# A change to a kernel

A Trainium2 kernel in Tile. Each change is traced through the code before it is run; then its result is given, and at the end why.

## The kernel

This version passes the check below.

~~~python
from contextlib import ExitStack
import concourse.bass as bass
import concourse.tile as tile
from concourse import mybir
from concourse.masks import make_identity
from concourse._compat import with_exitstack
F32 = mybir.dt.float32
I32 = mybir.dt.int32
BF16 = mybir.dt.bfloat16
F16 = mybir.dt.float16
U16 = mybir.dt.uint16
AF = mybir.ActivationFunctionType
ALU = mybir.AluOpType
AX = mybir.AxisListType
P = 128
N_HEADS = 32
GROUP = 64
LN_EPS = 1e-5
RMS_EPS = 2.0**-23
MASKED = -3.0e38
XS = 2048.0
PS = 32768.0
F16_SAFE = 60000.0
@with_exitstack
def macaron_block(
    ctx: ExitStack,
    tc: tile.TileContext,
    x: bass.AP,
    wq_t: bass.AP,
    wk_t: bass.AP,
    wv_t: bass.AP,
    wo_t: bass.AP,
    w_gate_up: bass.AP,
    w_proj: bass.AP,
    out: bass.AP,
):
    nc = tc.nc
    B, T, D = x.shape
    FF = w_proj.shape[1]
    TB, DC, FC = T // P, D // P, FF // P
    DK = D // N_HEADS
    HJ = N_HEADS // DC
    VC = 2 * DK + 1
    const = ctx.enter_context(tc.tile_pool(name="const", bufs=1))
    wpool = ctx.enter_context(tc.tile_pool(name="weights", bufs=1))
    xpool = ctx.enter_context(tc.tile_pool(name="x", bufs=3 * TB))
    xspool = ctx.enter_context(tc.tile_pool(name="xs", bufs=1))
    hpool = ctx.enter_context(tc.tile_pool(name="h", bufs=FC))
    work = ctx.enter_context(tc.tile_pool(name="work", bufs=2))
    small = ctx.enter_context(tc.tile_pool(name="small", bufs=4))
    dram = ctx.enter_context(tc.tile_pool(name="dram", bufs=2, space=bass.MemoryType.DRAM))
    ps_mm = ctx.enter_context(tc.tile_pool(name="ps_mm", bufs=4, space=bass.MemoryType.PSUM))
    ident = const.tile([P, P], F32, name="ident")
    make_identity(nc, ident)
    ones = const.tile([P, P], F32, name="ones")
    nc.vector.memset(ones, 1.0)
    mhalf = const.tile([P, TB], F32, name="mhalf")
    nc.vector.memset(mhalf, -0.5)
    window = const.tile([P, 2 * P], F32, name="window")
    nc.gpsimd.memset(window, 0.0)
    nc.gpsimd.affine_select(
        out=window, in_=window, compare_op=ALU.is_ge, fill=MASKED,
        base=P, pattern=[[-1, 2 * P]], channel_multiplier=1,
    )
    nc.gpsimd.affine_select(
        out=window, in_=window, compare_op=ALU.is_ge, fill=MASKED,
        base=0, pattern=[[1, 2 * P]], channel_multiplier=-1,
    )
    v_hl = [const.tile([P, TB, HJ, VC], F16, name=f"v_hl{n}") for n in range(2)]
    for v in v_hl:
        nc.gpsimd.memset(v, 1.0)
    last_table = [None]
    def table(ins):
        if last_table[0] is not None:
            tc.add_manual_dep(
                ins.ins, last_table[0].name,
                mybir.DependencyInfo(mybir.DependencyClass.NoSync, mybir.DependencyReason.DATA),
                reason="table order",
            )
        last_table[0] = ins.ins
    def pow2_floor(dst, src, lim):
        nc.vector.tensor_scalar(dst, src, 2.0**-lim, 2.0**lim, ALU.max, ALU.min)
        nc.vector.tensor_scalar(
            dst.bitcast(I32), dst.bitcast(I32), 0x7F800000, None, ALU.bitwise_and
        )
    xts = {}
    def load_x(b):
        xts[b] = []
        for t in range(TB):
            xt = xpool.tile([P, D], F32, tag="x", name=f"x_{b}_{t}")
            nc.sync.dma_start(xt, x[b, t * P : (t + 1) * P, :])
            xts[b].append(xt)
    wguT = wpool.tile([P, FC, 2 * DC, P], BF16, name="wguT")
    wpT = wpool.tile([P, FC, D], BF16, name="wpT")
    hs_scale = const.tile([P, FC], F32, name="hs_scale")
    hs_inv = const.tile([P, FC], F32, name="hs_inv")
    up_scale = const.tile([P, FC], F32, name="up_scale")
    def quantise(stage, src, name):
        n0, n1 = src.shape[1], src.shape[2]
        ng = n0 * n1 // GROUP
        wf = stage.tile([P, n0, n1], F32, tag="wf", name=f"wf_{name}")
        nc.sync.dma_start(wf, src)
        wa = stage.tile([P, n0, n1], BF16, tag="wa", name=f"wa_{name}")
        nc.scalar.activation(wa, wf, AF.Abs)
        sign = stage.tile([P, n0, n1], BF16, tag="sign", name=f"sign_{name}")
        nc.scalar.activation(sign, wf, AF.Sign)
        def grouped(t):
            return t.rearrange("p a b -> p (a b)").rearrange("p (g e) -> p g e", e=GROUP)
        def spread(t):
            return t.unsqueeze(2).to_broadcast([P, ng, GROUP])
        ssum = small.tile([P, ng], F32, tag="q_sum", name=f"qsum_{name}")
        nc.vector.tensor_reduce(ssum, grouped(wa), AX.X, ALU.add)
        sc = small.tile([P, ng], BF16, tag="q_sc", name=f"qsc_{name}")
        nc.vector.tensor_scalar(sc, ssum, 1.0 / GROUP, 1e-8, ALU.mult, ALU.max)
        limit = small.tile([P, ng], F32, tag="q_lim", name=f"qlim_{name}")
        nc.vector.tensor_scalar(limit, sc, 257.0 / 512.0, None, ALU.mult)
        what = stage.tile([P, n0, n1], BF16, tag="what", name=f"what_{name}")
        nc.vector.tensor_tensor(grouped(what), grouped(wa), spread(limit), ALU.is_gt)
        nc.gpsimd.tensor_tensor(grouped(what), grouped(what), spread(sc), ALU.mult)
        wt = stage.tile([P, n0, n1], BF16, tag="wt", name=f"wt_{name}")
        nc.vector.tensor_tensor(wt, what, wa, ALU.subtract)
        nc.vector.tensor_tensor(wt, wa, wt, ALU.add)
        nc.vector.tensor_tensor(wt, wt, sign, ALU.mult)
        return sc, wt.rearrange("p a b -> p (a b)")
    def quantise_gate_up(stage, c):
        src = w_gate_up.rearrange("(i c p) d -> c p i d", i=2, p=P)[c]
        sc, wt = quantise(stage, src, f"gu{c}")
        nc.sync.dma_start_transpose(wguT[:, c], wt)
        top = small.tile([P, 2], F32, tag="q_top", name=f"qtop_{c}")
        nc.vector.tensor_reduce(top, sc.rearrange("p (i g) -> p i g", i=2), AX.X, ALU.max)
        col = slice(c, c + 1)
        bound = small.tile([P, 1], F32, tag="q_bnd", name=f"qbnd_{c}")
        nc.vector.scalar_tensor_tensor(
            bound, top[:, 0:1], 666.0 * 666.0 / F16_SAFE, top[:, 1:2], ALU.mult, ALU.mult
        )
        nc.vector.reciprocal(bound, bound)
        pow2_floor(hs_scale[:, col], bound, 60)
        nc.vector.reciprocal(hs_inv[:, col], hs_scale[:, col])
        nc.vector.tensor_scalar(up_scale[:, col], hs_scale[:, col], 1.0 / XS, None, ALU.mult)
    def quantise_proj(stage, u):
        src = w_proj.rearrange("(i p) h -> p i h", p=P)[:, :, 2 * P * u : 2 * P * (u + 1)]
        sc, wt = quantise(stage, src, f"p{u}")
        wtT = stage.tile([P, DC, 2, P], BF16, tag="q_T", name=f"qT_{u}")
        nc.sync.dma_start_transpose(wtT.rearrange("p i k d -> p (i k) d"), wt)
        for k in range(2):
            c = 2 * u + k
            nc.vector.tensor_scalar(
                wpT[:, c, :].rearrange("p (i d) -> p i d", d=P), wtT[:, :, k, :],
                hs_inv[:, c : c + 1], None, ALU.mult,
            )
    qkv_scale = const.tile([P, 3], F32, name="qkv_scale")
    exp_scale = const.tile([P, 1], F32, name="exp_scale")
    v_inv = const.tile([P, 1], F32, name="v_inv")
    def attention_scales(stage):
        top = small.tile([P, 3], F32, tag="a_top", name="a_top")
        for n, src in enumerate((wq_t, wk_t, wv_t)):
            half = small.tile([P, 2], F32, tag="a_half", name=f"a_half_{n}")
            for i in range(2):
                w = stage.tile([P, 2, D], F32, tag="wf", name=f"aw_{n}_{i}")
                nc.sync.dma_start(w, src[2 * i : 2 * i + 2].rearrange("j p c f -> p j (c f)"))
                nc.vector.tensor_reduce(
                    half[:, i : i + 1], w.rearrange("p a b -> p (a b)"), AX.X, ALU.max,
                    apply_absolute_value=True,
                )
            nc.vector.tensor_reduce(top[:, n : n + 1], half, AX.X, ALU.max)
        pt = ps_mm.tile([P, P], F32, tag="mm", name="a_pt")
        nc.tensor.transpose(pt[:3, :], top, ident)
        s = small.tile([P, 1], F32, tag="a_s", name="a_s")
        nc.vector.tensor_reduce(s[:3], pt[:3, :], AX.X, ALU.max)
        nc.vector.tensor_scalar(s[:3], s[:3], D / F16_SAFE, 2.0**-40, ALU.mult, ALU.max)
        nc.vector.reciprocal(s[:3], s[:3])
        pow2_floor(s[:3], s[:3], 40)
        diag = small.tile([P, 3], F32, tag="a_diag", name="a_diag")
        nc.vector.tensor_scalar(diag[:3], ident[:3, :3], s[:3], None, ALU.mult)
        pb = ps_mm.tile([P, 3], F32, tag="mm", name="a_pb")
        nc.tensor.matmul(pb, ones[:3, :], diag[:3], start=True, stop=True)
        nc.vector.tensor_copy(qkv_scale, pb)
        ab = small.tile([P, 1], F32, tag="a_ab", name="a_ab")
        nc.vector.tensor_tensor(ab, qkv_scale[:, 0:1], qkv_scale[:, 1:2], ALU.mult)
        nc.vector.tensor_scalar(ab, ab, -(float(DK) ** 0.5), None, ALU.mult)
        nc.vector.reciprocal(exp_scale, ab)
        nc.vector.reciprocal(v_inv, qkv_scale[:, 2:3])
    def inv_sqrt(dst, src):
        nc.gpsimd.tensor_tensor(dst, src, mhalf[:, : src.shape[1]], ALU.pow)
    def norm_stats(xt, name, scale):
        n = len(xt)
        mv = small.tile([P, n, 2], F32, tag="mv", name=f"mv_{name}")
        for t in range(n):
            st = small.tile([P, 6], F32, tag="st", name=f"st_{name}_{t}")
            nc.vector.bn_stats(st, xt[t])
            nc.vector.bn_aggr(mv[:, t, :], st)
        rstd = small.tile([P, n], F32, tag="rstd", name=f"rstd_{name}")
        nc.vector.tensor_scalar(rstd, mv[:, :, 1], LN_EPS, None, ALU.add)
        inv_sqrt(rstd, rstd)
        if scale != 1.0:
            nc.vector.tensor_scalar(rstd, rstd, scale, None, ALU.mult)
        return mv, rstd
    def normalise(xt, mv, rstd, t, name):
        xn = work.tile([P, D], F32, tag="xn", name=f"xn_{name}")
        nc.vector.tensor_scalar(
            xn, xt, mv[:, t, 0:1], rstd[:, t : t + 1], ALU.subtract, ALU.mult
        )
        return xn
    def split_block(xs, xn, t, name):
        xh = work.tile([P, 2, D], F16, tag="xh", name=f"xh_{name}")
        nc.scalar.copy(xh[:, 0], xn)
        nc.vector.tensor_tensor(xh[:, 1], xn, xh[:, 0], ALU.subtract)
        nc.sync.dma_start_transpose(xs[:, t], xh.rearrange("p s d -> p (s d)"))
    def norm_split(b, name, pool, again=False):
        xs = pool.tile([P, TB, 2 * DC, P], F16, tag="xs", name=f"xs_{name}", bufs=1)
        if again:
            for t in range(TB):
                xt = work.tile([P, D], F32, tag="xin", name=f"xin_{name}_{t}")
                nc.sync.dma_start(xt, x[b, t * P : (t + 1) * P, :])
                mv, rstd = norm_stats([xt], f"{name}_{t}", XS)
                split_block(xs, normalise(xt, mv, rstd, 0, f"{name}_{t}"), t, f"{name}_{t}")
        else:
            mv, rstd = norm_stats(xts[b], name, XS)
            for t in range(TB):
                xn = normalise(xts[b][t], mv, rstd, t, f"{name}_{t}")
                split_block(xs, xn, t, f"{name}_{t}")
        return xs
    def norm_full(b):
        mv, rstd = norm_stats(xts[b], f"b{b}", 1.0)
        xs = xspool.tile([P, DC, T], F32, tag="xsf", name=f"xs_b{b}")
        for t in range(TB):
            xn = normalise(xts[b][t], mv, rstd, t, f"b{b}_{t}")
            pt = ps_mm.tile([P, DC, P], F32, tag="mm", name=f"ptn_b{b}_{t}")
            for c in range(DC):
                nc.tensor.transpose(pt[:, c, :], xn[:, c * P : (c + 1) * P], ident)
            nc.scalar.copy(xs[:, :, t * P : (t + 1) * P], pt)
        return xs
    class Hidden:
        def __init__(self, b, kind, xs, pool, bufs=FC):
            self.b, self.name, self.xs = b, f"{kind}{b}", xs
            self.pool, self.bufs = pool, bufs
            self.sumsq = pool.tile([P, T], F32, tag="ss", name=f"ss_{self.name}", bufs=1)
            self.h = {}
        def matmuls(self, c, i):
            ps = ps_mm.tile([P, TB, P], F32, tag="mm", name=f"gu_{self.name}_{c}_{i}")
            for k in range(DC):
                for s in range(2):
                    nc.tensor.matmul(
                        ps, wguT[:, c, i * DC + k, :], self.xs[:, :, s * DC + k, :],
                        start=(k == 0 and s == 0), stop=(k == DC - 1 and s == 1),
                    )
            return ps.rearrange("p t c -> p (t c)")
        def gate(self, c):
            ps = self.matmuls(c, 0)
            self.hf = work.tile([P, T], F32, tag="hf", name=f"hf_{self.name}_{c}", bufs=3)
            table(nc.scalar.activation(self.hf, ps, AF.Silu, scale=1.0 / XS))
        def up(self, c):
            ps = self.matmuls(c, 1)
            hf = self.hf
            nc.vector.scalar_tensor_tensor(
                hf, ps, up_scale[:, c : c + 1], hf, ALU.mult, ALU.mult
            )
            ht = self.pool.tile(
                [P, 2, T], F16, tag="h", name=f"hs_{self.name}_{c}", bufs=self.bufs
            )
            nc.scalar.copy(ht[:, 0], hf)
            nc.gpsimd.tensor_tensor(ht[:, 1], hf, ht[:, 0], ALU.subtract)
            inv = hs_inv[:, c : c + 1]
            if c == 0:
                nc.scalar.activation(self.sumsq, hf, AF.Square, scale=inv)
            else:
                sq = work.tile([P, T], F32, tag="sq", name=f"sq_{self.name}_{c}", bufs=1)
                nc.scalar.activation(sq, hf, AF.Square, scale=inv)
                nc.gpsimd.tensor_tensor(self.sumsq, self.sumsq, sq, ALU.add)
            self.h[c] = ht
        def project(self, ps, t, c):
            for s in range(2):
                nc.tensor.matmul(
                    ps, self.h[c][:, s, t * P : (t + 1) * P], wpT[:, c, :],
                    start=(c == 0 and s == 0), stop=(c == FC - 1 and s == 1),
                )
        def rms(self):
            ms = ps_mm.tile([P, TB], F32, tag="mm", name=f"ms_{self.name}")
            for t in range(TB):
                nc.tensor.matmul(
                    ms[:, t : t + 1], self.sumsq[:, t * P : (t + 1) * P], ones[:, 0:1],
                    start=True, stop=True,
                )
            half = small.tile([P, TB], F32, tag="half", name=f"rms_{self.name}")
            nc.vector.tensor_scalar(half, ms, 1.0 / FF, RMS_EPS, ALU.mult, ALU.add)
            inv_sqrt(half, half)
            nc.vector.tensor_scalar(half, half, 0.5, None, ALU.mult)
            self.half = half
        def add(self, ps, t):
            xt = xts[self.b][t]
            nc.vector.scalar_tensor_tensor(
                xt, ps, self.half[:, t : t + 1], xt, ALU.mult, ALU.add
            )
    def second_half(hidden, kind, prepare=None):
        b = hidden.b
        if kind == "a" and b not in xts:
            load_x(b)
        hidden.rms()
        if prepare:
            prepare()
        for t in range(TB):
            ps = ps_mm.tile([P, D], F32, tag="mm", name=f"o_{hidden.name}_{t}")
            for c in range(FC):
                hidden.project(ps, t, c)
                if c == FC - 1:
                    hidden.add(ps, t)
                    if kind == "c":
                        nc.sync.dma_start(out[b, t * P : (t + 1) * P, :], xts[b][t])
                if c % 4 == 3:
                    yield
        if kind == "c":
            xts.pop(b)
    ready = {}
    def prepare(kind, b):
        ready[kind, b] = norm_split(b, f"{kind}{b}", xspool, again=kind == "a")
    def ffn(kind, b, then=None):
        hidden = Hidden(b, kind, ready.pop((kind, b)), hpool)
        for c in range(FC):
            hidden.gate(c)
            yield
            hidden.up(c)
            yield
        yield from second_half(hidden, kind, then)
    xsf, wts, qk = {}, {}, {}
    def load_weights(b, j):
        w = {}
        for n, src in (("q", wq_t), ("k", wk_t), ("v", wv_t)):
            w[n] = attn.tile([P, DC, P], F32, tag=f"w{n}", name=f"w{n}_{b}_{j}")
            nc.sync.dma_start(w[n], src[j])
        w["o"] = attn.tile([P, D], F32, tag="wo", name=f"wo_{b}_{j}", bufs=2)
        nc.sync.dma_start(w["o"], wo_t[j * P : (j + 1) * P, :])
        wts[b, j] = w
    def project_q(b, j):
        load_weights(b, j)
        qk[b, j] = [attn.tile([P, 2, 2, T], F16, tag="qkt", name=f"qkt_{b}_{j}")]
        project_one(b, j, 0)
    def project_one(b, j, i):
        terms = qk[b, j][0]
        ps = ps_mm.tile([P, T], F32, tag="mm", name=f"{'qk'[i]}_{b}_{j}")
        for k in range(DC):
            nc.tensor.matmul(
                ps, wts[b, j]["qk"[i]][:, k, :], xsf[b][:, k, :],
                start=(k == 0), stop=(k == DC - 1),
            )
        sc = qkv_scale[:, i : i + 1]
        nc.scalar.activation(terms[:, i, 0], ps, AF.Copy, scale=sc)
        nc.vector.scalar_tensor_tensor(
            terms[:, i, 1], ps, sc, terms[:, i, 0], ALU.mult, ALU.subtract
        )
    def project_k(b, j):
        project_one(b, j, 1)
        (terms,) = qk[b, j]
        scratch = dram.tile([2, 2, P, T], F16, tag="qk", name=f"qkd_{b}_{j}")
        nc.sync.dma_start(scratch.rearrange("i s p t -> p i s t"), terms)
        st = []
        for i in range(2):
            s = attn.tile([P, DC, T], F16, tag=f"st{i}", name=f"st{i}_{b}_{j}", bufs=2)
            rows = s.rearrange("(g r) a t -> r g a t", r=4)
            for r in range(4):
                term = r // 2 if i == 0 else r % 2
                nc.sync.dma_start(
                    rows[r], scratch[i, term].rearrange("(g a) t -> g a t", a=4)
                )
            st.append(s)
        qk[b, j] = st
    def project_v(b, j):
        ps = ps_mm.tile([P, TB, P], F32, tag="mm", name=f"v_{b}_{j}")
        for t in range(TB):
            for k in range(DC):
                nc.tensor.matmul(
                    ps[:, t, :], xsf[b][:, k, t * P : (t + 1) * P], wts[b, j]["v"][:, k, :],
                    start=(k == 0), stop=(k == DC - 1),
                )
        v = v_hl[j % 2].rearrange("p t h c -> p (t h) c")
        psv = ps.rearrange("p t (h d) -> p (t h) d", d=DK)
        sc = qkv_scale[:, 2:3]
        nc.scalar.activation(v[:, :, 0:DK], psv, AF.Copy, scale=sc)
        nc.vector.scalar_tensor_tensor(
            v[:, :, DK : 2 * DK], psv, sc, v[:, :, 0:DK], ALU.mult, ALU.subtract
        )
    class Pair:
        def __init__(self, b, j, t):
            self.b, self.j, self.t = b, j, t
            self.n = 2 if t else 1
            self.uid = f"{b}_{j}_{t}"
            self.pr, self.low, self.pT = [], [], []
        def scores(self, half):
            t, n = self.t, self.n
            N = n * P
            keys = slice((t + 1 - n) * P, (t + 1) * P)
            rows = slice(t * P, (t + 1) * P)
            qs, ks = qk[self.b, self.j]
            uid = f"{self.uid}_{half}"
            sc = ps_sc.tile([P, 4, 2 * P], F32, tag="sc", name=f"sc_{uid}")
            for pp in range(2):
                for i in range(2):
                    r = slice(64 * i, 64 * i + 64)
                    nc.tensor.matmul(
                        sc[:, 2 * i + pp, :N], qs[r, 2 * half + pp, rows],
                        ks[r, 2 * half + pp, keys], start=True, stop=True,
                    )
            pr = attn.tile([P, 4, N], F32, tag="pr", name=f"pr_{uid}", bufs=2)
            low = small.tile([P, 4], F32, tag="low", name=f"low_{uid}")
            for m in range(4):
                nc.vector.tensor_tensor_reduce(
                    out=pr[:, m], in0=sc[:, m, :N], in1=window[:, (2 - n) * P :],
                    scale=exp_scale, scalar=3.4e38, op0=ALU.add, op1=ALU.min,
                    accum_out=low[:, m : m + 1],
                )
            self.pr.append(pr)
            self.low.append(low)
        def exponentials(self):
            n, N = self.n, self.n * P
            for pr, low in zip(self.pr, self.low):
                for m in range(4):
                    table(
                        nc.scalar.activation(
                            pr[:, m], pr[:, m], AF.Exp, bias=low[:, m : m + 1], scale=-1.0
                        )
                    )
            for half, pr in enumerate(self.pr):
                uid = f"{self.uid}_{half}"
                hl = attn.tile([P, 2, 4, N], F16, tag="hl", name=f"hl_{uid}", bufs=2)
                nc.scalar.activation(hl[:, 0], pr, AF.Copy, scale=PS)
                nc.vector.scalar_tensor_tensor(
                    hl[:, 1], pr, PS, hl[:, 0], ALU.mult, ALU.subtract
                )
                pT = attn.tile([P, 2, 4, n, P], F16, tag="pT", name=f"pT_{uid}", bufs=2)
                nc.sync.dma_start_transpose(
                    pT.rearrange("p s m n r -> p (s m n) r"),
                    hl.rearrange("p s m c -> p (s m c)"),
                )
                self.pT.append(pT)
        def weighted(self, half):
            t, n = self.t, self.n
            if half == 0:
                self.av = ps_av.tile([P, HJ, VC], F32, tag="av", name=f"av_{self.uid}")
            pT, v = self.pT[half], v_hl[self.j % 2]
            for pp in range(2):
                for i in range(2):
                    h = (2 * half + pp) * 2 + i
                    for s in range(2):
                        for m in range(n):
                            nc.tensor.matmul(
                                self.av[:, h, :], pT[:, s, 2 * i + pp, m, :],
                                v[:, t + 1 - n + m, h, :],
                                start=(s == 0 and m == 0), stop=(s == 1 and m == n - 1),
                            )
        def combine(self):
            av = self.av
            rden = small.tile([P, HJ], F32, tag="rden", name=f"rden_{self.uid}")
            nc.vector.reciprocal(rden, av[:, :, 2 * DK])
            o = attn.tile([P, HJ, DK], F32, tag="o", name=f"o_{self.uid}", bufs=2)
            nc.vector.tensor_reduce(
                o, av[:, :, 0 : 2 * DK].rearrange("p h (s d) -> p h d s", d=DK), AX.X, ALU.add
            )
            nc.vector.scalar_tensor_tensor(
                o, o, v_inv, rden.unsqueeze(2).to_broadcast([P, HJ, DK]), ALU.mult, ALU.mult
            )
            self.o = o
        def turn(self):
            pt = ps_mm.tile([P, P], F32, tag="mm", name=f"pto_{self.uid}")
            nc.tensor.transpose(pt, self.o.rearrange("p h d -> p (h d)"), ident)
            self.oT = attn.tile([P, P], F32, tag="oT", name=f"oT_{self.uid}", bufs=2)
            nc.scalar.copy(self.oT, pt)
        def finish(self):
            xt = xts[self.b][self.t]
            ps = ps_mm.tile([P, D], F32, tag="mm", name=f"wo_{self.uid}")
            nc.tensor.matmul(ps, self.oT, wts[self.b, self.j]["o"], start=True, stop=True)
            nc.vector.tensor_tensor(xt, ps, xt, ALU.add)
    for b in range(2):
        load_x(b)
    with (
        tc.tile_pool(name="stage", bufs=2) as stage,
        tc.tile_pool(name="ps_acc", bufs=4, space=bass.MemoryType.PSUM) as ps_acc,
    ):
        first = [
            Hidden(0, "a", norm_split(0, "a0", stage), stage, 5),
            Hidden(1, "a", norm_split(1, "a1", xspool), hpool),
        ]
        acc = [ps_acc.tile([P, D], F32, tag="acc", name=f"o_a0_{t}") for t in range(TB)]
        def project_first(c):
            for t in range(TB):
                first[0].project(acc[t], t, c)
        for c in range(FC):
            quantise_gate_up(stage, c)
            if c % 2 == 1:
                quantise_proj(stage, c // 2)
            first[0].gate(c)
            first[0].up(c)
            if c >= 3:
                project_first(c - 3)
            first[1].gate(c)
            first[1].up(c)
        attention_scales(stage)
        for c in range(FC - 3, FC):
            project_first(c)
        first[0].rms()
        for t in range(TB):
            first[0].add(acc[t], t)
    attn = ctx.enter_context(tc.tile_pool(name="attn", bufs=1))
    ps_sc = ctx.enter_context(tc.tile_pool(name="ps_sc", bufs=1, space=bass.MemoryType.PSUM))
    ps_av = ctx.enter_context(tc.tile_pool(name="ps_av", bufs=2, space=bass.MemoryType.PSUM))
    def attend(b):
        xsf[b] = norm_full(b)
    rest = second_half(first[1], "a", lambda: prepare("a", 2))
    next(rest)
    attend(0)
    next(rest)
    next(rest)
    project_q(0, 0)
    next(rest)
    project_k(0, 0)
    next(rest)
    project_v(0, 0)
    for _ in rest:
        pass
    EIGHTH = FC // 2
    def stream():
        yield from ffn("a", 2)
        yield from ffn("c", 0, lambda: prepare("a", 3))
        for b in range(2, B - 1):
            yield from ffn("a", b + 1, lambda b=b: prepare("c", b - 1))
            yield from ffn("c", b - 1, (lambda b=b: prepare("a", b + 2)) if b + 2 < B else None)
        yield from ffn("c", B - 2)
    def shares(b):
        if b == 0:
            return [4] * 8 + [1] * 8
        if b == 1:
            return [3, 3, 2] + [5] * 6 + [2] + [2, 2, 3, 3, 3, 3]
        if b == B - 2:
            return [8] * 4 + [4] * 4 + [8] * 4 + [2] * 4
        if b == B - 1:
            return [3, 3, 2] + [4] * 8 + [2] * 4 + [0]
        return [8] * 4 + [4] * 4 + [8] * 4 + [4] * 4
    def extra(b, n):
        j, k = n // TB + 1, n % TB
        if j < DC:
            return [project_q, project_k, project_v][k : k + 1], b, j
        if b + 1 < B:
            return [project_q, project_k, project_v][k : k + 1], b + 1, 0
        return [], b, j
    ffns = stream()
    old, older = None, None
    for b in range(B):
        for n, share in enumerate(shares(b)):
            pair = Pair(b, n // TB, n % TB)
            fs, pb, pj = extra(b, n)
            steps = [
                (lambda o=older: o and o.finish()),
                (lambda: pair.scores(0)),
                (lambda: pair.scores(1)),
                (lambda o=old: (pair.exponentials(), o and o.weighted(0))),
                (lambda o=old: o and (o.weighted(1), o.combine())),
                (lambda: [f(pb, pj) for f in fs]),
                (lambda o=old: o and o.turn()),
            ]
            if b + 1 < B and n == 11:
                steps[5] = lambda: attend(b + 1)
            done = 0
            for i, step in enumerate(steps):
                upto = (share * (i + 1) + len(steps) - 1) // len(steps)
                while done < upto:
                    next(ffns, None)
                    done += 1
                step()
            older, old = old, pair
            if n == 1 and b in (1, B - 1):
                prepare("c", b - 1)
    older.finish()
    old.weighted(0)
    old.weighted(1)
    old.combine()
    next(ffns, None)
    old.turn()
    next(ffns, None)
    old.finish()
    prepare("c", B - 1)
    for _ in ffns:
        pass
    for _ in ffn("c", B - 1):
        pass
def kernel(L0_attn_x, L0_attn_Wq, L0_attn_Wk, L0_attn_Wv, L0_attn_Wo, L0_ffn_w_gate_up, L0_ffn_w_proj):
    import numpy as np
    import concourse.bacc as bacc
    from concourse.bass_utils import run_bass_kernel_spmd
    def blocks(w):
        return w.reshape(4, P, 4, P).transpose(0, 3, 2, 1)
    def paired(w):
        w = np.asarray(w)
        return w.reshape(4, 4, 2, 16, w.shape[1]).transpose(0, 2, 3, 1, 4).reshape(w.shape)
    nc = bacc.Bacc("TRN2", target_bir_lowering=False, num_devices=1)
    arrays = {
        "x_dram": L0_attn_x,
        "wq_t_dram": blocks(paired(L0_attn_Wq)),
        "wk_t_dram": blocks(paired(L0_attn_Wk)),
        "wv_t_dram": blocks(np.asarray(L0_attn_Wv)),
        "wo_t_dram": np.asarray(L0_attn_Wo).T,
        "w_gate_up_dram": L0_ffn_w_gate_up,
        "w_proj_dram": L0_ffn_w_proj,
    }
    arrays = {name: np.ascontiguousarray(a) for name, a in arrays.items()}
    args = [
        nc.dram_tensor(name, a.shape, mybir.dt.from_np(a.dtype), kind="ExternalInput").ap()
        for name, a in arrays.items()
    ]
    args.append(nc.dram_tensor("out_dram", arrays["x_dram"].shape, F32, kind="ExternalOutput").ap())
    with tile.TileContext(nc) as tc:
        macaron_block(tc, *args)
    r = run_bass_kernel_spmd(nc, [arrays], core_ids=[0])
    return r.results[0]["out_dram"]
~~~

## The check

Each version is built for the chip and then run in the instruction-level simulator with its race detector on. The run must end, and the outputs must be finite and agree with the reference within bounds. A version can fail by a data race, a semaphore race, a deadlock, NaN or inf, wrong values, a read of memory that it has not written, or a refusal by the build. The simulator fills memory that was never written with NaN and refuses most reads of bytes that still belong to an earlier tile. Tile gives a tile its slot at its first write; tiles of one tag take their slots in the order in which the code first writes them, while other ready work may be reordered; a deadlock over slots is found when the kernel is built.

## Change 1, to the kernel above

~~~diff
--- before.py
+++ after.py
@@ -43,17 +43,20 @@
     VC = 2 * DK + 1
     const = ctx.enter_context(tc.tile_pool(name="const", bufs=1))
     wpool = ctx.enter_context(tc.tile_pool(name="weights", bufs=1))
-    xpool = ctx.enter_context(tc.tile_pool(name="x", bufs=3 * TB))
+    xpool = ctx.enter_context(tc.tile_pool(name="x", bufs=2 * TB))
     xspool = ctx.enter_context(tc.tile_pool(name="xs", bufs=1))
     hpool = ctx.enter_context(tc.tile_pool(name="h", bufs=FC))
     work = ctx.enter_context(tc.tile_pool(name="work", bufs=2))
     small = ctx.enter_context(tc.tile_pool(name="small", bufs=4))
     dram = ctx.enter_context(tc.tile_pool(name="dram", bufs=2, space=bass.MemoryType.DRAM))
     ps_mm = ctx.enter_context(tc.tile_pool(name="ps_mm", bufs=4, space=bass.MemoryType.PSUM))
+    ps_x = ps_mm
     ident = const.tile([P, P], F32, name="ident")
     make_identity(nc, ident)
     ones = const.tile([P, P], F32, name="ones")
     nc.vector.memset(ones, 1.0)
+    ones16 = const.tile([P, 1], BF16, name="ones16")
+    nc.vector.memset(ones16, 1.0)
     mhalf = const.tile([P, TB], F32, name="mhalf")
     nc.vector.memset(mhalf, -0.5)
     window = const.tile([P, 2 * P], F32, name="window")
@@ -84,11 +87,15 @@
             dst.bitcast(I32), dst.bitcast(I32), 0x7F800000, None, ALU.bitwise_and
         )
     xts = {}
-    def load_x(b):
+    after_a = {b: dram.tile([T, D], F32, tag=f"xa{b}", name=f"xa_{b}", bufs=1) for b in range(B)}
+    after_b = {b: dram.tile([T, D], F32, tag=f"xb{b}", name=f"xb_{b}", bufs=1) for b in range(B)}
+    def block(src, t):
+        return src[t * P : (t + 1) * P, :]
+    def load_row(b, src):
         xts[b] = []
         for t in range(TB):
             xt = xpool.tile([P, D], F32, tag="x", name=f"x_{b}_{t}")
-            nc.sync.dma_start(xt, x[b, t * P : (t + 1) * P, :])
+            nc.sync.dma_start(xt, block(src, t))
             xts[b].append(xt)
     wguT = wpool.tile([P, FC, 2 * DC, P], BF16, name="wguT")
     wpT = wpool.tile([P, FC, D], BF16, name="wpT")
@@ -144,9 +151,9 @@
         nc.sync.dma_start_transpose(wtT.rearrange("p i k d -> p (i k) d"), wt)
         for k in range(2):
             c = 2 * u + k
-            nc.vector.tensor_scalar(
-                wpT[:, c, :].rearrange("p (i d) -> p i d", d=P), wtT[:, :, k, :],
-                hs_inv[:, c : c + 1], None, ALU.mult,
+            nc.scalar.activation(
+                wpT[:, c, :].rearrange("p (i d) -> p i d", d=P), wtT[:, :, k, :], AF.Copy,
+                scale=hs_inv[:, c : c + 1],
             )
     qkv_scale = const.tile([P, 3], F32, name="qkv_scale")
     exp_scale = const.tile([P, 1], F32, name="exp_scale")
@@ -190,10 +197,8 @@
             nc.vector.bn_stats(st, xt[t])
             nc.vector.bn_aggr(mv[:, t, :], st)
         rstd = small.tile([P, n], F32, tag="rstd", name=f"rstd_{name}")
-        nc.vector.tensor_scalar(rstd, mv[:, :, 1], LN_EPS, None, ALU.add)
+        nc.vector.tensor_scalar(rstd, mv[:, :, 1], LN_EPS, scale**-2, ALU.add, ALU.mult)
         inv_sqrt(rstd, rstd)
-        if scale != 1.0:
-            nc.vector.tensor_scalar(rstd, rstd, scale, None, ALU.mult)
         return mv, rstd
     def normalise(xt, mv, rstd, t, name):
         xn = work.tile([P, D], F32, tag="xn", name=f"xn_{name}")
@@ -201,31 +206,36 @@
             xn, xt, mv[:, t, 0:1], rstd[:, t : t + 1], ALU.subtract, ALU.mult
         )
         return xn
-    def split_block(xs, xn, t, name):
+    def split_block(xs, xn, t, name, lo_engine=None):
         xh = work.tile([P, 2, D], F16, tag="xh", name=f"xh_{name}")
         nc.scalar.copy(xh[:, 0], xn)
-        nc.vector.tensor_tensor(xh[:, 1], xn, xh[:, 0], ALU.subtract)
+        (lo_engine or nc.vector).tensor_tensor(xh[:, 1], xn, xh[:, 0], ALU.subtract)
         nc.sync.dma_start_transpose(xs[:, t], xh.rearrange("p s d -> p (s d)"))
-    def norm_split(b, name, pool, again=False):
-        xs = pool.tile([P, TB, 2 * DC, P], F16, tag="xs", name=f"xs_{name}", bufs=1)
-        if again:
-            for t in range(TB):
-                xt = work.tile([P, D], F32, tag="xin", name=f"xin_{name}_{t}")
-                nc.sync.dma_start(xt, x[b, t * P : (t + 1) * P, :])
-                mv, rstd = norm_stats([xt], f"{name}_{t}", XS)
-                split_block(xs, normalise(xt, mv, rstd, 0, f"{name}_{t}"), t, f"{name}_{t}")
-        else:
-            mv, rstd = norm_stats(xts[b], name, XS)
-            for t in range(TB):
-                xn = normalise(xts[b][t], mv, rstd, t, f"{name}_{t}")
-                split_block(xs, xn, t, f"{name}_{t}")
+    def split_tile(pool, name):
+        return pool.tile([P, TB, 2 * DC, P], F16, tag="xs", name=f"xs_{name}", bufs=1)
+    def norm_block(xs, xt, t, name):
+        mv, rstd = norm_stats([xt], f"{name}_{t}", XS)
+        split_block(xs, normalise(xt, mv, rstd, 0, f"{name}_{t}"), t, f"{name}_{t}")
+    def norm_split(name, src):
+        xs = split_tile(xspool, name)
+        for t in range(TB):
+            xt = work.tile([P, D], F32, tag="xt", name=f"xin_{name}_{t}")
+            nc.sync.dma_start(xt, block(src, t))
+            norm_block(xs, xt, t, name)
+        return xs
+    def norm_first(tiles, name, pool):
+        xs = split_tile(pool, name)
+        mv, rstd = norm_stats(tiles, name, XS)
+        for t in range(TB):
+            xn = normalise(tiles[t], mv, rstd, t, f"{name}_{t}")
+            split_block(xs, xn, t, f"{name}_{t}", nc.gpsimd if t % 2 else nc.vector)
         return xs
     def norm_full(b):
         mv, rstd = norm_stats(xts[b], f"b{b}", 1.0)
         xs = xspool.tile([P, DC, T], F32, tag="xsf", name=f"xs_b{b}")
         for t in range(TB):
             xn = normalise(xts[b][t], mv, rstd, t, f"b{b}_{t}")
-            pt = ps_mm.tile([P, DC, P], F32, tag="mm", name=f"ptn_b{b}_{t}")
+            pt = ps_x.tile([P, DC, P], F32, tag="mm", name=f"ptn_b{b}_{t}")
             for c in range(DC):
                 nc.tensor.transpose(pt[:, c, :], xn[:, c * P : (c + 1) * P], ident)
             nc.scalar.copy(xs[:, :, t * P : (t + 1) * P], pt)
@@ -274,53 +284,67 @@
                     ps, self.h[c][:, s, t * P : (t + 1) * P], wpT[:, c, :],
                     start=(c == 0 and s == 0), stop=(c == FC - 1 and s == 1),
                 )
+        def squares(self):
+            ss = self.sumsq
+            s12 = work.tile([P, 2, T], BF16, tag="sq", name=f"s12_{self.name}", bufs=1)
+            s3 = work.tile([P, T], BF16, tag="s3", name=f"s3_{self.name}", bufs=1)
+            nc.scalar.copy(s12[:, 0], ss)
+            nc.gpsimd.tensor_tensor(ss, ss, s12[:, 0], ALU.subtract)
+            nc.scalar.copy(s12[:, 1], ss)
+            nc.gpsimd.tensor_tensor(s3, ss, s12[:, 1], ALU.subtract)
+            self.terms = [s12[:, 0], s12[:, 1], s3]
         def rms(self):
-            ms = ps_mm.tile([P, TB], F32, tag="mm", name=f"ms_{self.name}")
+            ms = ps_x.tile([P, TB], F32, tag="mm", name=f"ms_{self.name}")
             for t in range(TB):
-                nc.tensor.matmul(
-                    ms[:, t : t + 1], self.sumsq[:, t * P : (t + 1) * P], ones[:, 0:1],
-                    start=True, stop=True,
-                )
+                for n, term in enumerate(self.terms):
+                    nc.tensor.matmul(
+                        ms[:, t : t + 1], term[:, t * P : (t + 1) * P], ones16,
+                        start=(n == 0), stop=(n == 2),
+                    )
             half = small.tile([P, TB], F32, tag="half", name=f"rms_{self.name}")
             nc.vector.tensor_scalar(half, ms, 1.0 / FF, RMS_EPS, ALU.mult, ALU.add)
             inv_sqrt(half, half)
             nc.vector.tensor_scalar(half, half, 0.5, None, ALU.mult)
             self.half = half
-        def add(self, ps, t):
-            xt = xts[self.b][t]
+        def add(self, ps, t, xt):
             nc.vector.scalar_tensor_tensor(
                 xt, ps, self.half[:, t : t + 1], xt, ALU.mult, ALU.add
             )
-    def second_half(hidden, kind, prepare=None):
+    ready, finished = {}, set()
+    def source(kind, b):
+        return x[b] if kind == "a" else after_b[b]
+    def second_half(hidden, kind, ahead=None):
         b = hidden.b
-        if kind == "a" and b not in xts:
-            load_x(b)
-        hidden.rms()
-        if prepare:
-            prepare()
+        hidden.squares()
         for t in range(TB):
+            if kind == "c" and b == B - 1:
+                xt = xts[b][t]
+            else:
+                xt = work.tile([P, D], F32, tag="xt", name=f"xt_{hidden.name}_{t}")
+                nc.sync.dma_start(xt, block(source(kind, b), t))
             ps = ps_mm.tile([P, D], F32, tag="mm", name=f"o_{hidden.name}_{t}")
             for c in range(FC):
+                if ahead and (ahead[0] == "a" or ahead[1] in finished):
+                    prepare(*ahead)
+                    ahead = None
                 hidden.project(ps, t, c)
+                if t == 0 and c == FC - 1:
+                    hidden.rms()
                 if c == FC - 1:
-                    hidden.add(ps, t)
-                    if kind == "c":
-                        nc.sync.dma_start(out[b, t * P : (t + 1) * P, :], xts[b][t])
+                    hidden.add(ps, t, xt)
+                    nc.sync.dma_start(block(out[b] if kind == "c" else after_a[b], t), xt)
                 if c % 4 == 3:
-                    yield
-        if kind == "c":
-            xts.pop(b)
-    ready = {}
+                    yield 1.5
     def prepare(kind, b):
-        ready[kind, b] = norm_split(b, f"{kind}{b}", xspool, again=kind == "a")
-    def ffn(kind, b, then=None):
+        ready[kind, b] = norm_split(f"{kind}{b}", source(kind, b))
+    def ffn(kind, b, ahead=None):
         hidden = Hidden(b, kind, ready.pop((kind, b)), hpool)
         for c in range(FC):
             hidden.gate(c)
-            yield
+            yield 1.0
             hidden.up(c)
-            yield
-        yield from second_half(hidden, kind, then)
+            yield 1.0
+        yield from second_half(hidden, kind, ahead)
     xsf, wts, qk = {}, {}, {}
     def load_weights(b, j):
         w = {}
@@ -336,7 +360,7 @@
         project_one(b, j, 0)
     def project_one(b, j, i):
         terms = qk[b, j][0]
-        ps = ps_mm.tile([P, T], F32, tag="mm", name=f"{'qk'[i]}_{b}_{j}")
+        ps = ps_x.tile([P, T], F32, tag="mm", name=f"{'qk'[i]}_{b}_{j}")
         for k in range(DC):
             nc.tensor.matmul(
                 ps, wts[b, j]["qk"[i]][:, k, :], xsf[b][:, k, :],
@@ -364,7 +388,7 @@
             st.append(s)
         qk[b, j] = st
     def project_v(b, j):
-        ps = ps_mm.tile([P, TB, P], F32, tag="mm", name=f"v_{b}_{j}")
+        ps = ps_x.tile([P, TB, P], F32, tag="mm", name=f"v_{b}_{j}")
         for t in range(TB):
             for k in range(DC):
                 nc.tensor.matmul(
@@ -425,7 +449,7 @@
                 nc.vector.scalar_tensor_tensor(
                     hl[:, 1], pr, PS, hl[:, 0], ALU.mult, ALU.subtract
                 )
-                pT = attn.tile([P, 2, 4, n, P], F16, tag="pT", name=f"pT_{uid}", bufs=2)
+                pT = attn.tile([P, 2, 4, n, P], F16, tag="pT", name=f"pT_{uid}", bufs=4)
                 nc.sync.dma_start_transpose(
                     pT.rearrange("p s m n r -> p (s m n) r"),
                     hl.rearrange("p s m c -> p (s m c)"),
@@ -434,7 +458,9 @@
         def weighted(self, half):
             t, n = self.t, self.n
             if half == 0:
-                self.av = ps_av.tile([P, HJ, VC], F32, tag="av", name=f"av_{self.uid}")
+                bank = ps_av.tile([P, 512], F32, tag="av", name=f"av_{self.uid}")
+                self.av = bank[:, : HJ * VC].rearrange("p (h c) -> p h c", c=VC)
+                self.pt = bank[:, 512 - P :]
             pT, v = self.pT[half], v_hl[self.j % 2]
             for pp in range(2):
                 for i in range(2):
@@ -459,51 +485,66 @@
             )
             self.o = o
         def turn(self):
-            pt = ps_mm.tile([P, P], F32, tag="mm", name=f"pto_{self.uid}")
+            pt = self.pt
             nc.tensor.transpose(pt, self.o.rearrange("p h d -> p (h d)"), ident)
             self.oT = attn.tile([P, P], F32, tag="oT", name=f"oT_{self.uid}", bufs=2)
             nc.scalar.copy(self.oT, pt)
         def finish(self):
             xt = xts[self.b][self.t]
-            ps = ps_mm.tile([P, D], F32, tag="mm", name=f"wo_{self.uid}")
+            ps = ps_x.tile([P, D], F32, tag="mm", name=f"wo_{self.uid}")
             nc.tensor.matmul(ps, self.oT, wts[self.b, self.j]["o"], start=True, stop=True)
             nc.vector.tensor_tensor(xt, ps, xt, ALU.add)
-    for b in range(2):
-        load_x(b)
+            if self.j < DC - 1:
+                return
+            if self.b == B - 1:
+                if self.t == 0:
+                    ready["c", self.b] = split_tile(xspool, f"c{self.b}")
+                norm_block(ready["c", self.b], xt, self.t, f"c{self.b}")
+            else:
+                nc.sync.dma_start(block(after_b[self.b], self.t), xt)
+                if self.t == TB - 1:
+                    finished.add(self.b)
     with (
-        tc.tile_pool(name="stage", bufs=2) as stage,
+        tc.tile_pool(name="stage", bufs=3) as stage,
         tc.tile_pool(name="ps_acc", bufs=4, space=bass.MemoryType.PSUM) as ps_acc,
     ):
-        first = [
-            Hidden(0, "a", norm_split(0, "a0", stage), stage, 5),
-            Hidden(1, "a", norm_split(1, "a1", xspool), hpool),
-        ]
+        load_row(0, x[0])
+        first = [Hidden(0, "a", norm_first(xts[0], "a0", stage), stage, 6)]
         acc = [ps_acc.tile([P, D], F32, tag="acc", name=f"o_a0_{t}") for t in range(TB)]
         def project_first(c):
             for t in range(TB):
                 first[0].project(acc[t], t, c)
-        for c in range(FC):
-            quantise_gate_up(stage, c)
-            if c % 2 == 1:
-                quantise_proj(stage, c // 2)
-            first[0].gate(c)
-            first[0].up(c)
-            if c >= 3:
-                project_first(c - 3)
-            first[1].gate(c)
-            first[1].up(c)
-        attention_scales(stage)
-        for c in range(FC - 3, FC):
-            project_first(c)
+        LAG, BEHIND = 1, 4
+        for c in range(FC + max(LAG, BEHIND)):
+            if c < FC:
+                quantise_gate_up(stage, c)
+                if c == 0:
+                    prepare("a", 1)
+                    first.append(Hidden(1, "a", ready.pop(("a", 1)), hpool))
+                if c % 2 == 1:
+                    quantise_proj(stage, c // 2)
+                first[0].gate(c)
+                first[0].up(c)
+            if BEHIND <= c < FC + BEHIND:
+                project_first(c - BEHIND)
+            if LAG <= c < FC + LAG:
+                first[1].gate(c - LAG)
+                first[1].up(c - LAG)
+            if c == FC - 4:
+                attention_scales(stage)
+        first[0].squares()
         first[0].rms()
         for t in range(TB):
-            first[0].add(acc[t], t)
+            first[0].add(acc[t], t, xts[0][t])
     attn = ctx.enter_context(tc.tile_pool(name="attn", bufs=1))
     ps_sc = ctx.enter_context(tc.tile_pool(name="ps_sc", bufs=1, space=bass.MemoryType.PSUM))
-    ps_av = ctx.enter_context(tc.tile_pool(name="ps_av", bufs=2, space=bass.MemoryType.PSUM))
+    ps_av = ctx.enter_context(tc.tile_pool(name="ps_av", bufs=1, space=bass.MemoryType.PSUM))
+    ps_x = ctx.enter_context(tc.tile_pool(name="ps_x", bufs=1, space=bass.MemoryType.PSUM))
     def attend(b):
+        if b not in xts:
+            load_row(b, after_a[b])
         xsf[b] = norm_full(b)
-    rest = second_half(first[1], "a", lambda: prepare("a", 2))
+    rest = second_half(first[1], "a", ("a", 2))
     next(rest)
     attend(0)
     next(rest)
@@ -515,24 +556,15 @@
     project_v(0, 0)
     for _ in rest:
         pass
-    EIGHTH = FC // 2
+    order = [("a", 2), ("a", 3)]
+    for b in range(4, B):
+        order += [("c", b - 4), ("a", b)]
+    order += [("c", b) for b in range(B - 4, B)]
     def stream():
-        yield from ffn("a", 2)
-        yield from ffn("c", 0, lambda: prepare("a", 3))
-        for b in range(2, B - 1):
-            yield from ffn("a", b + 1, lambda b=b: prepare("c", b - 1))
-            yield from ffn("c", b - 1, (lambda b=b: prepare("a", b + 2)) if b + 2 < B else None)
-        yield from ffn("c", B - 2)
-    def shares(b):
-        if b == 0:
-            return [4] * 8 + [1] * 8
-        if b == 1:
-            return [3, 3, 2] + [5] * 6 + [2] + [2, 2, 3, 3, 3, 3]
-        if b == B - 2:
-            return [8] * 4 + [4] * 4 + [8] * 4 + [2] * 4
-        if b == B - 1:
-            return [3, 3, 2] + [4] * 8 + [2] * 4 + [0]
-        return [8] * 4 + [4] * 4 + [8] * 4 + [4] * 4
+        for n, (kind, b) in enumerate(order):
+            if (kind, b) not in ready:
+                prepare(kind, b)
+            yield from ffn(kind, b, order[n + 1] if n + 1 < len(order) else None)
     def extra(b, n):
         j, k = n // TB + 1, n % TB
         if j < DC:
@@ -540,45 +572,49 @@
         if b + 1 < B:
             return [project_q, project_k, project_v][k : k + 1], b + 1, 0
         return [], b, j
+    PAIRS = DC * TB
+    LAG_AV = 1
+    HELD = 8.0
+    rate = ((len(order) - 1) * (2 * FC + 1.5 * 4 * TB) - 1.5 * HELD) / (B * PAIRS)
     ffns = stream()
-    old, older = None, None
-    for b in range(B):
-        for n, share in enumerate(shares(b)):
-            pair = Pair(b, n // TB, n % TB)
-            fs, pb, pj = extra(b, n)
-            steps = [
-                (lambda o=older: o and o.finish()),
-                (lambda: pair.scores(0)),
-                (lambda: pair.scores(1)),
-                (lambda o=old: (pair.exponentials(), o and o.weighted(0))),
-                (lambda o=old: o and (o.weighted(1), o.combine())),
-                (lambda: [f(pb, pj) for f in fs]),
-                (lambda o=old: o and o.turn()),
+    given = 0.0
+    pairs = {}
+    def at(n, action):
+        if 0 <= n < B * PAIRS:
+            action(pairs[n])
+    def weighted(pair):
+        pair.weighted(1)
+        pair.combine()
+    for n in range(B * PAIRS + LAG_AV + 2):
+        steps = [lambda: at(n - LAG_AV - 1, Pair.turn)]
+        if n < B * PAIRS:
+            b, m = divmod(n, PAIRS)
+            pairs[n] = pair = Pair(b, m // TB, m % TB)
+            fs, pb, pj = extra(b, m)
+            steps += [
+                lambda: pair.scores(0),
+                lambda: at(n - LAG_AV - 1, Pair.finish),
+                lambda: pair.scores(1),
+                lambda: (pair.exponentials(), at(n - LAG_AV, lambda p: p.weighted(0))),
+                lambda: at(n - LAG_AV, weighted),
             ]
-            if b + 1 < B and n == 11:
-                steps[5] = lambda: attend(b + 1)
-            done = 0
-            for i, step in enumerate(steps):
-                upto = (share * (i + 1) + len(steps) - 1) // len(steps)
-                while done < upto:
-                    next(ffns, None)
-                    done += 1
-                step()
-            older, old = old, pair
-            if n == 1 and b in (1, B - 1):
-                prepare("c", b - 1)
-    older.finish()
-    old.weighted(0)
-    old.weighted(1)
-    old.combine()
-    next(ffns, None)
-    old.turn()
-    next(ffns, None)
-    old.finish()
-    prepare("c", B - 1)
+            if b + 1 < B and m == 11:
+                steps.append(lambda: attend(b + 1))
+            elif fs:
+                steps.append(lambda: fs[0](pb, pj))
+        else:
+            steps += [
+                lambda: at(n - LAG_AV, lambda p: p.weighted(0)),
+                lambda: at(n - LAG_AV - 1, Pair.finish),
+                lambda: at(n - LAG_AV, weighted),
+            ]
+        for i, step in enumerate(steps):
+            if n >= B * PAIRS and i % 2 == 0:
+                next(ffns)
+            while n < B * PAIRS and given < rate * (n + (i + 1) / len(steps)):
+                given += next(ffns)
+            step()
     for _ in ffns:
-        pass
-    for _ in ffn("c", B - 1):
         pass
 def kernel(L0_attn_x, L0_attn_Wq, L0_attn_Wk, L0_attn_Wv, L0_attn_Wo, L0_ffn_w_gate_up, L0_ffn_w_proj):
     import numpy as np
~~~

### Trace

1. Hunks, in order.
 - Pools: `x` shrinks from 12 to 8 bufs; `ps_x = ps_mm`; new const `ones16`.
 - `after_a`, `after_b`: DRAM tiles, one tag per batch; `load_row` replaces `load_x`.
 - `quantise_proj` moves its multiply to ScalarE.
 - `norm_stats` folds the scale into `rstd` before the power.
 - Norm helpers: `split_block` gains `lo_engine`; `norm_split` reads DRAM through work tag `xt`.
 - `squares`: sumsq becomes three BF16 terms (tags `sq`, `s3`); `rms` sums them; `ps_x` holds it.
 - `second_half`: reloads `xt`, prepares ahead, runs `rms` late, stores to `after_a` or `out`.
 - `pT` bufs 4; `av` and `pt` share one bank.
 - `finish` stores `after_b` or normalises directly.
 - Phase one: stage bufs 3, `h` bufs 6, LAG 1, BEHIND 4.
 - `ps_av` 1 buf, new `ps_x` 1 buf; a rate-driven main loop.

2. Shapes. TB=4, D=512, DC=4, DK=16, HJ=8, VC=33. The rate formula's `1.5 * 4 * TB` assumes FC/4=4, so FC=16. B is not printed; `order` needs B≥4. Values for 4 and 8 are tried below.

3. SBUF bytes per partition, with 32-byte rounding. Const: 512+512+32+32+1024+4224+192+96 = 6624. Weights 49152, x 16384, xs+xsf 16384, h+ss 34816. Work: xn 4096, xh 4096, xt 4096, hf 6144, sq 2048, s3 1024 = 21504. Small: 640+13·128 = 2304. Permanent sum 147168. Stage: 14336·3 = 43008, plus xs 8192, ss 2048, h 12288 = 65536. Attn: weights 6144, wo 4096, qkt 4096, st 16384, pr 8192, hl 8192, pT 16384, o and oT 2048 = 65536. Both phases total 212704. The Trainium skill's SBUF page gives 224 KiB less 16 KiB of scratch, 212992. It fits, but the margin is thin, and the rounding is the residual risk.

4. PSUM. Phase one: ps_mm 4 + ps_acc 4 = 8. Later: ps_mm 4, `sc` 4·256·4 = 4096 bytes = 2 banks, ps_av 1, ps_x 1 = 8. It fits.

5. Does `ps_x` resolve properly? It is rebound in the same function, so closures take `ps_mm` in phase one and the new pool afterwards. `first[0].rms()` runs before rebinding. Closed.

6. New operands. The ScalarE copy takes `scale=hs_inv[:, c : c + 1]`, a [P,1] F32 per-partition scale, in SBUF, with hs_inv of 2u and 2u+1 written because `c % 2 == 1` precedes it. The GpSimd subtract has SBUF operands only. Norm: ((var+eps)·2^-22)^-0.5 equals 2048·rstd, the same value; with scale 1.0 the factor is 1.

7. `squares`: s1=bf16(ss), ss−s1, s2, then s3; three 8-bit mantissas carry nearly all of fp32. The `rms` matmul has BF16 on both sides into F32. Each column's group is finished before the next `start=True`, and the PSUM page says that start clears bits, not data, so earlier columns survive. Is `sq` (bufs 1) needed again before `s12` is released? `rms` is called at t=0, c=15, before any later `up`. Closed.

8. The shared bank. `av` uses columns 0–263 and `pt` 384–511. The transpose may clear the accumulation bits of the bank. By then `combine` has read `av`, since the transpose reads `self.o`, which combine wrote. So PE and VectorE are ordered by data in that bank. Slot: pair n is weighted at iteration n+1 and turned at n+2, in step 0, before pair n+1's `weighted(0)` there. One buffer suffices.

9. `pT`: iteration n+1 makes two new tiles before weighting the two old ones: 4 live, bufs 4. `wo` with bufs 2: wo of j+2 is loaded at iteration 4j+4 while `finish` of j's last pair is at 4j+5. That finish needs oT, ps_x and wo_j, none of which depends on wo_{j+2}; the q tile ahead of it in `ps_x` reads only wq and xsf. No cycle.

10. `v_hl`: project_v for j+1 at 4j+2; readers of that buffer (j−1) end at 4j. `st` j+2 is at 4j+5, after the last scores at 4j+3. `xsf` is rewritten at m=11, after project_v of j=3 at m=10.

11. `xt`, bufs 2. In `second_half` one tile is held through the 16 projections while `prepare` writes four more. The held tile is released by `add`, which needs project and rms and nothing from the xin tiles. Whichever slot the later xin load waits for, its release does not lead back. The xs slot: gates of the current hidden are all emitted before its second half. Closed.

12. x pool, 8 slots: row 2 is loaded at n=27; row 0's last use is finish of pair 15 at n=17. Row 1 is loaded at n=11 beside row 0.

13. Are DRAM rows written before read? One ffn is 32+24=56 units. For B=8, len(order)=14, rate=(13·56−12)/128=5.59. attend(1) reads after_a[1], fully stored when `rest` is exhausted. attend(2) at n=27: given about 151 against 56. attend(3): 240 against 112. attend(4), n=59: 330 against 224. attend(7), n=107: 598 against 560. For after_b: c0 starts at 112, finished at n=17, about 95. c5 starts at 616, finished at n=97, 542. c6 starts at 672, finished at n=113, 632. For B=4, rate 4.19: attend(3) 180 against 112; c2 starts at 224, finished at n=49, 205. All in order.

14. The last row. after_b[B−1] is never written; is it read? `ahead=("c",B-1)` is blocked because finished never holds B−1. `ready` gets it at pair BP−4, iteration BP−2. There given is at least 716−8.4=707.6; the last gate/up yield of c6 is at 704, so xs is free in code order. B=4: 268−6.3=261.7 against 256. Good. The tail takes 3·2=6 nexts; 8 held yields remain at most one short through overshoot, so c(B−1) does not start before finish of the last pair at BP+1. It uses `xts[b][t]`, and `out` of every row is stored.

15. Phase one. At iteration c, h[c] is written before project_first(c−4): 5 live, bufs 6. wpT[c−4] exists: c=4 uses 0, written at c=1. first[1] runs one behind with `prepare("a", 1)` at c=0. Iterations reach 19, so project 15 is done. `attention_scales` at c=12 borrows `wf` in tag order. Closed.

16. Unaccessed tiles after_a[0] and after_b[B−1] are only declared; the printed code gives them no read. No fault has been found. The riskiest access is the after_b read in `prepare`, closed by `ahead[1] in finished` and the unit counts in step 13; next is the thin SBUF margin. The forecast is a pass.

Verdict before the run: it passes the check (chance of passing: 83 in 100).

### Result

The version passed the check.

## Why change 1 passed

A near version deadlocked:

~~~text
DeadlockException: Deadlock detected!
Tile pT_0_0_2_1_2679 (needed by I-2680, InstDmaTransposeAnt from kernel.py::444) is waiting for a slot of tag 'pT' of pool 'attn' (bufs=4); all of that tag's slots are held by pT_0_0_0_1_2404, pT_0_0_1_0_2525, pT_0_0_1_1_2530, pT_0_0_2_0_2674.
If the tiles on a line above must be live at the same time, raise bufs= for their tag or give some of them another tag.
  line 628, in kernel: with tile.TileContext(nc, linearize=True) as tc:
~~~

From that version to this one (the hunks that bear on the fault; 13 others are left out):

~~~diff
--- before.py
+++ after.py
@@ -557,5 +574,5 @@
         return [], b, j
     PAIRS = DC * TB
-    LAG_AV = 2
+    LAG_AV = 1
     HELD = 8.0
     rate = ((len(order) - 1) * (2 * FC + 1.5 * 4 * TB) - 1.5 * HELD) / (B * PAIRS)
@@ -579,6 +596,5 @@
                 lambda: at(n - LAG_AV - 1, Pair.finish),
                 lambda: pair.scores(1),
-                lambda: at(n - LAG_AV, lambda p: p.weighted(0)),
-                lambda: pair.exponentials(),
+                lambda: (pair.exponentials(), at(n - LAG_AV, lambda p: p.weighted(0))),
                 lambda: at(n - LAG_AV, weighted),
             ]
@@ -626,5 +642,5 @@
     ]
     args.append(nc.dram_tensor("out_dram", arrays["x_dram"].shape, F32, kind="ExternalOutput").ap())
-    with tile.TileContext(nc, linearize=True) as tc:
+    with tile.TileContext(nc) as tc:
         macaron_block(tc, *args)
     r = run_bass_kernel_spmd(nc, [arrays], core_ids=[0])
~~~

The place the near version's message names is tag `pT`, `bufs=4`, with no slot to spare. The code's rule: `exponentials` makes two `pT` tiles per pair, and one is last read by `weighted(0)`, the other by `weighted(1)`. With `LAG_AV = 1`, iteration n writes pair n's two tiles while only pair n-1's two are unread: four. In code order `(pair.exponentials(), at(n - LAG_AV, lambda p: p.weighted(0)))` and the next step then free pair n-1's tiles before the next pair needs any.

The near version had `LAG_AV = 2`. In iteration 2 it ran `weighted(0)` of pair 0, which freed `pT_0_0_0_0`, and then `exponentials` of pair 2. The first new tile, `pT_0_0_2_0_2674`, took that slot. The second, `pT_0_0_2_1_2679`, found all four held: pair 0's second half, both of pair 1, and its own sibling. Pair 0's second half is freed only by `weighted(1)`, which the code placed after `exponentials`. The message gives the slot rule and names these holders.

That build also had `linearize=True`, which likely kept `weighted(1)` from moving ahead; no run of that lag without it is shown. The version here needs no such reordering.

The simulator pass settles nothing about the chip.

The trace in hindsight. Step 9 decided it: "4 live, bufs 4", which the near version's message bears out, since a lag of two needs a fifth tile before `weighted(1)`.

Step 11 is false in "The held tile is released by `add`": in `second_half` the store after it, `nc.sync.dma_start(block(out[b] if kind == "c" else after_a[b], t), xt)`, still reads `xt`, so that store is the release. The build found no cycle there.

The sums of step 3 recount correctly and the build accepted them. Steps 13 and 14 rest on trial values of 4 and 8 for `B`, which is not printed; their counts hold for those values, and the pass supports the order only for the real one.

To carry over. When a change alters how many pairs a consumer lags its producer, count the live tiles of the shared tag at the moment of the next allocation, in code order, including which consuming step comes before that allocation.
